# A change to a kernel

A Trainium2 kernel in raw Bass. Each change is traced through the code before it is run; then its result is given, and at the end why.

## The inputs

From the reference program:

~~~python
kernel_name = 'mk_hybrid_d2_jaxref_r8_d2ea3f'
~~~

The reference program's inputs, by name, type and shape:

~~~text
L0_attn_a_x: float32 [8, 256, 128]
L0_attn_a_W_dq: float32 [32, 128]
L0_attn_a_W_uq: float32 [128, 32]
L0_attn_a_W_dkv: float32 [32, 128]
L0_attn_a_W_uk: float32 [128, 32]
L0_attn_a_W_uv: float32 [128, 32]
L0_attn_a_W_o: float32 [128, 128]
L0_attn_b_Wq: float32 [128, 128]
L0_attn_b_bq: float32 [128]
L0_attn_b_Wk: float32 [128, 128]
L0_attn_b_bk: float32 [128]
L0_attn_b_Wv: float32 [128, 128]
L0_attn_b_bv: float32 [128]
L0_attn_b_Wf: float32 [16, 128]
L0_attn_b_bf: float32 [16]
L0_attn_b_Wo: float32 [128, 128]
L0_attn_b_bo: float32 [128]
L0_ffn_w_gate: float32 [352, 128]
L0_ffn_w_up: float32 [352, 128]
L0_ffn_w_down: float32 [128, 352]
L1_attn_a_lmlg: float32 [128]
L1_attn_a_theta: float32 [128]
L1_attn_a_last_conv_init: float32 [128]
L1_attn_b_w_qkv: float32 [128, 3072]
L1_attn_b_w_gate: float32 [128, 1024]
L1_attn_b_w_out: float32 [1024, 128]
L1_ffn_wqkv: float32 [2, 128, 1536]
L1_ffn_q_scale: float32 [2, 64]
L1_ffn_k_scale: float32 [2, 64]
L1_ffn_wo: float32 [2, 512, 128]
L1_ffn_ln_g: float32 [2, 128]
L1_ffn_ln_b: float32 [2, 128]
L1_ffn_w1: float32 [2, 128, 682]
L1_ffn_b1: float32 [2, 682]
L1_ffn_w2: float32 [2, 341, 128]
L1_ffn_b2: float32 [2, 128]
~~~

## The kernel

This version passes the check below. Parts that the changes do not touch are left out, as marked.

~~~python
from contextlib import ExitStack
import numpy as np
import concourse.bass as bass
from concourse import mybir
F32 = mybir.dt.float32
BF16 = mybir.dt.bfloat16
U32 = mybir.dt.uint32
ALU = mybir.AluOpType
ACT = mybir.ActivationFunctionType
AX = mybir.AxisListType
P = 128
NB = 8
NT = 2
T = NT * P
C = 128
# ... lines 16 to 22 left out
AH, AHD, KVL, QL = 16, 8, 32, 32
# ... lines 24 to 28 left out
FH, FHD = 8, 64
F_UNITS = 6
HID = 341
FCH = 114
FROWS = [FCH, FCH, HID - 2 * FCH]
# ... lines 34 to 40 stand in the diff
                 (f"ln_g{_l}", 1), (f"ln_b{_l}", 1), (f"b1_{_l}", 6), (f"b2_{_l}", C)]
G_LAYOUT = [("wqkvG", 3 * LH * LHD), ("wgG", LH * LHD), ("woG", 8 * C)]
def pack_views(tensor, layout):
    views, at = {}, 0
# ... lines 45 to 56 left out
COUNTS = {
# ... lines 58 to 64 left out
    "ffn4": {
        "dve_chain": 14, "quant_chain": 9, "var_ready": 1, "rstd_ready": 1, "xh_ready": 1,
        "xq_ready": 1, "xT_psum": 1, "xT_ready": 1, "gu_ready": NT, "silu_ready": NT, "h_ready": NT,
        "hq_ready": 1, "hqT_psum": NT, "hqT_ready": NT, "down_ready": 1, "down_used": 1,
    },
    "forget": {
        "dve_chain": 21, "var_ready": 1, "rstd_ready": 1, "xh_ready": 1,
        "stage_ready": 1, "xT_psum": 1, "xT_ready": 1, "c_proj": NT, "c_act": NT, "c_y": 1,
        "yT_psum": 1, "yT_ready": 1, "down_ready": 1, "down_used": 1,
# ... lines 74 to 80 stand in the diff
        "yT_psum": NT, "yT_ready": NT, "down_ready": 1, "down_used": 1, "shift_done": 32,
    },
    "mlp": {
        "dve_chain": 9, "hvar_ready": 1, "hrstd_ready": 1, "hn_ready": 1, "xT_psum": 1, "xT_ready": 1,
        "ag_ready": NCH, "gelu_ready": NCH, "f_ready": NCH, "down_ready": 1, "down_used": 1,
    },
    "lin": {
        "dve_chain": 5 + 2 * GROUPS, "var_ready": 1, "rstd_ready": 1, "xh_ready": 1,
        "stage_ready": 1, "xT_psum": 1, "xT_ready": 1, "p_ready": 16, "p_used": 16, "phi_done": 8,
        "lin_s": LH, "lin_st": LH, "lin_av": GROUPS, "lin_y": GROUPS,
        "yT_psum": 4, "yT_ready": 4, "down_ready": 1, "down_used": 1,
    },
}
COUNTS["mlp_last"] = dict(COUNTS["mlp"], dve_chain=15, var_ready=1, rstd_ready=1, xh_ready=1)
# ... lines 95 to 101 stand in the diff
CREDITS = {"xT_ready": 1, "misc_used": 1, "exp_ready": 4, "pt_ready": 2, "pt_copied": 2,
           "pv_done": 2, "o_used": 1, "h_ready": 2, "down_used": 1, "hqT_psum": 1,
           "shift_done": 16, "f_ready": 3, "p_used": 4, "phi_done": 2, "lin_st": 2, "lin_av": 2, "lin_y": 2}
NAMES = sorted({n for c in COUNTS.values() for n in c})
class Val:
    def __init__(self, sems, plan, at_stage):
        self.sems, self.counts = sems, COUNTS[plan[at_stage]]
        self.base = {n: CREDITS.get(n, 0) + NB * sum(COUNTS[k].get(n, 0) for k in plan[:at_stage])
                     for n in NAMES}
    def at(self, name, i, k):
        assert self.base[name] + k > 0 or (isinstance(i, int) and i * self.counts[name] + self.base[name] + k > 0), (name, k)
        return i * self.counts.get(name, 0) + self.base[name] + k
    def before(self, name):
        return self.base[name]
class Chain:
    def __init__(self, eng, val, name, i):
        self.eng, self.val, self.name, self.i, self.n = eng, val, name, i, 0
    def mark(self, ins):
        self.n += 1
        ins.then_inc(self.val.sems[self.name], 1)
        return self.n
    def wait(self, n):
        self.eng.wait_ge(self.val.sems[self.name], self.val.at(self.name, self.i, n))
    def link(self, ins):
        self.wait(self.mark(ins))
    def close(self):
        want = self.val.counts.get(self.name, 0)
        assert self.n == want, (self.name, self.n, want)
def build(nc, x, out, consts, w, plan):
    with ExitStack() as ctx:
        def sb(name, shape, dt=F32):
            return ctx.enter_context(nc.sbuf_tensor(name, shape, dt))
        sems = {n: ctx.enter_context(nc.semaphore(n)) for n in NAMES}
# ... lines 135 to 138 left out
        bank = [ctx.enter_context(nc.psum_tensor(f"bank{n}", [P, 512], F32)) for n in range(8)]
# ... lines 140 to 170 left out
        X = sb("X", [P, NB, NT, C])
# ... lines 172 to 182 left out
        ident = sb("ident", [P, P])
        identb = sb("identb", [P, P], BF16)
        masks = tmp["masks"]
        maskb = sb("maskb", [P, 2, 512], BF16)
# ... lines 187 to 195 left out
        nmax = sb("nmax", [P, A_UNITS, 4])
        prob = sb("prob", [P, 2, 512])
# ... lines 198 to 222 left out
        f_at = pack_views(packF, F_LAYOUT)
# ... lines 224 to 226 left out
        hT = sb("hT", [P, T])
        sq = tmp["sq"]; ssq = sb("ssq", [P, NT, 16, 1]); inv = sb("inv", [P, NT, 16, 1])
        t1 = tmp["t1"]; t2 = tmp["t2"]
        qk = sq
        qTF = tmp["qTF"]; vF = sb("vF", [P, NT, FH * FHD])
        denF = sb("denF", [P, NT, FH, 1]); rdenF = sb("rdenF", [P, NT, FH, 1])
        yF = tmp["yF"]; yTF = tmp["yTF"]
        nmaxF = sb("nmaxF", [P, F_UNITS, 4])
# ... lines 235 to 242 left out
        keysZ = tmp["keysG"]
# ... lines 244 to 262 left out
        layer = [sum(k == "win" for k in plan[:n + 1]) % 2 ^ 1 for n in range(len(plan))]
# ... lines 264 to 269 left out
        def _(sp):
            credit(sp, "shift_done")
            sp.dma_start(X[:], x).then_inc(x_loaded, 16)
            sp.wait_ge(setup_pool, 1)
            for dst, src in weight_loads:
                sp.dma_start(dst[:] if not isinstance(dst, bass.AP) else dst, src).then_inc(w_loaded, 16)
            for n, kind in enumerate(plan):
                if kind == "conv":
                    sp.wait_ge(sems["xh_ready"], vals[n - 2].at("xh_ready", NB - 1, 1))
# ... lines 279 to 282 left out
                with sp.Fori(0, NB) as i:
                    sp.wait_ge(sems["shift_done"], v.at("shift_done", i, 0))
                    sp.sem_inc(shift_started, 1)
                    sp.wait_ge(sems["down_used"], v.at("down_used", i, 1))
# ... lines 287 to 290 left out
            with sp.Fori(0, NB) as i:
                sp.wait_ge(sems["xh_ready"], v.at("xh_ready", i, 1))
                sp.sem_inc(shift_started, 1)
                sp.dma_start(out[:, bass.ds(i, 1)], X[:, bass.ds(i, 1)]).then_inc(out_stored, 16)
            sp.wait_ge(out_stored, 16 * NB)
        @block.gpsimd
        def _(pool):
# ... lines 298 to 305 left out
            pool.memset(hT[:], 0.0).then_inc(setup_pool, 1)
# ... lines 307 to 309 left out
            for n, kind in enumerate(plan):
                v = vals[n]
                if kind == "conv":
                    pool.wait_ge(setup_dve, N_SETUP)
                    pool.wait_ge(setup_act, 4)
                    pool.memset(keysZ[:], 0.0).then_inc(setup_pool, 1)
                if "lin" in plan[n + 1:n + 2]:
                    pool.wait_ge(sems["down_used"], v.before("down_used"))
                    pool.memset(keysZ[:, 4:8], 0.0).then_inc(setup_pool, 1)
# ... lines 319 to 321 left out
                def stage_copy(i):
                    ready = ANNOUNCES.get(plan[n - 1], "xh_ready")
                    pool.wait_ge(sems[ready], vals[n - 1].at(ready, i, 1))
                    pool.wait_ge(sems["xT_ready"], v.at("xT_ready", i, 0))
# ... lines 326 to 335 stand in the diff
                    if kind == "win":
                        rope_pool(i)
# ... lines 338 to 340 left out
                    if kind not in ("win", "mlp"):
                        rstd_of_batch(i)
        @block.vector
        def _(dve):
            def settle():
                dve.memset(scratch[:], 0.0)
            def normalise(v, i, ch):
# ... lines 348 to 354 left out
                dve.tensor_scalar(var[:], mv[:, :, 1], EPS, None, ALU.add).then_inc(sems["var_ready"], 1)
                dve.wait_ge(sems["rstd_ready"], v.at("rstd_ready", i, 1))
# ... lines 357 to 365 stand in the diff
                dve.wait_ge(sems["pv_done"], v.at("pv_done", i, u - 1))
                dve.tensor_copy(probT[:, u % 2], bank[4 + u % 2][:]).then_inc(sems["pt_copied"], 1)
            def attn_a(v, i):
                ch = Chain(dve, v, "dve_chain", i)
# ... lines 370 to 376 stand in the diff
                o = bank[7][:, 0:NT * AH * 9].rearrange("p (t h d) -> p t h d", t=NT, d=9)
                ch.link(dve.reciprocal(rden[:], o[:, :, :, 8:9]))
                y = yA[:].rearrange("p t (h d) -> p t h d", d=8)
                ch.mark(dve.tensor_tensor(y[:, 0], o[:, 0, :, 0:8], rden[:, 0].broadcast_to([P, AH, 8]), ALU.mult))
                dve.tensor_tensor(y[:, 1], o[:, 1, :, 0:8], rden[:, 1].broadcast_to([P, AH, 8]), ALU.mult).then_inc(sems["o_used"], 1)
                dve.wait_ge(sems["o_used"], v.at("o_used", i, 1))
                ch.link(dve.tensor_tensor(X[:, i], X[:, i], yA[:], ALU.add))
# ... lines 384 to 406 left out
            def residual(v, i, ch, src):
                dve.wait_ge(sems["down_ready"], v.at("down_ready", i, 1))
                dve.tensor_tensor(X[:, i].rearrange("p t c -> p (t c)"), X[:, i].rearrange("p t c -> p (t c)"),
                                  src, ALU.add).then_inc(sems["down_used"], 1)
                dve.wait_ge(sems["down_used"], v.at("down_used", i, 1))
                normalise(v, i, ch)
            def ffn4_x(v, i, vin):
                ch = Chain(dve, v, "quant_chain", i)
                dve.wait_ge(sems["xh_ready"], vin.at("xh_ready", i, 1))
                dve.wait_ge(sems["xT_ready"], v.at("xT_ready", i, 0))
                quantise([xq[:].rearrange("p (n k) -> p n k", k=FBL)], XH[:, i].rearrange("p t c -> p (t c)"),
                         NT * C // FBL, ch.link).then_inc(sems["xq_ready"], 1)
                ch.close()
            def ffn4_h(v, i, ch):
                for t in range(NT):
                    dve.wait_ge(sems["silu_ready"], v.at("silu_ready", i, t + 1))
                    dve.tensor_tensor(h[:, t], silu[:, t], bank[2 * t + 1][:, 0:FI], ALU.mult).then_inc(sems["h_ready"], 1)
                dve.wait_ge(sems["h_ready"], v.at("h_ready", i, NT))
                dve.wait_ge(sems["hqT_psum"], v.at("hqT_psum", i, 0))
                quantise([hq[:, t, 0:FI].rearrange("p (n k) -> p n k", k=FBL) for t in range(NT)],
                         h[:].rearrange("p t f -> p (t f)"), NT * FI // FBL, ch.link).then_inc(sems["hq_ready"], 1)
            def forget_step(v, s):
# ... lines 429 to 453 left out
                dve.tensor_tensor(yC[:].rearrange("p t (h d) -> p (t h) d", d=8), cnum[:].rearrange("p (c d) -> p c d", d=8),
                                  cden[:].rearrange("p (c o) -> p c o", o=1).broadcast_to([P, hd, 8]), ALU.mult).then_inc(sems["c_y"], 1)
                residual(v, s, ch, bank[3][:, 0:T])
                ch.close()
            def conv_step(v, i, vin):
# ... lines 459 to 461 left out
                ch.mark(dve.tensor_tensor(m2[:], cim[:], s_im[:], ALU.mult))
                ch.mark(dve.tensor_tensor(m3[:], cre[:], s_im[:], ALU.mult))
                ch.link(dve.tensor_tensor(m4[:], cim[:], s_re[:], ALU.mult))
                ch.mark(dve.tensor_tensor(m1[:], m1[:], m2[:], ALU.subtract))
                ch.link(dve.tensor_tensor(s_im[:], m3[:], m4[:], ALU.add))
                ch.link(dve.tensor_tensor(s_re[:], m1[:], XH[:, i], ALU.add))
                ch.link(dve.tensor_tensor(m2[:], s_re[:], XH[:, i], ALU.mult))
# ... lines 469 to 514 stand in the diff
                dve.wait_ge(sems["shift_done"], vin.at("shift_done", i, 32))
                dve.wait_ge(sems["down_used"], vin.at("down_used", i, 1))
                settle()
# ... lines 518 to 525 left out
                dve.tensor_scalar(hvar[:], mv[:, :, 1], EPS, None, ALU.add).then_inc(sems["hvar_ready"], 1)
                dve.wait_ge(sems["hrstd_ready"], v.at("hrstd_ready", i, 1))
                dve.wait_ge(sems["xT_ready"], v.at("xT_ready", i, 0))
# ... lines 529 to 534 left out
                for c in range(NCH):
                    n = FROWS[c]
                    dve.wait_ge(sems["gelu_ready"], v.at("gelu_ready", i, c + 1))
                    dve.scalar_tensor_tensor(ff[0:n, c], bank[c][0:n, 0:T], b1s[0:n, l, c:c + 1], gl[0:n, c], ALU.add,
                                             ALU.mult).then_inc(sems["f_ready"], 1)
                dve.wait_ge(sems["down_ready"], v.at("down_ready", i, 1))
                dve.tensor_tensor(XH[:, i].rearrange("p t c -> p (t c)"), XH[:, i].rearrange("p t c -> p (t c)"),
                                  bank[3][:, 0:T], ALU.add).then_inc(sems["down_used"], 1)
                if last:
                    dve.wait_ge(sems["down_used"], v.at("down_used", i, 1))
# ... lines 545 to 547 left out
            def lin(v, i):
# ... lines 549 to 560 left out
                for s in range(LH + 4):
                    if s < LH:
                        dve.wait_ge(sems["lin_s"], v.at("lin_s", i, s + 1))
                        dve.wait_ge(sems["lin_av"], v.at("lin_av", i, s // 2 - 1))
                        dve.tensor_tensor(ST[:, s % 4], bank[4 + s % 2][:, 0:3 * P], maskG[:], ALU.mult).then_inc(sems["lin_st"], 1)
                    if s >= 4 and s % 2 == 0:
# ... lines 567 to 573 left out
                        for c in range(4):
                            hh, t = 2 * g + c // 2, c % 2
                            cols = slice(LHD * hh, LHD * hh + LHD)
# ... lines 577 to 582 left out
            dve.tensor_copy(identb[:], ident[:]).then_inc(setup_dve, 1)
            dve.tensor_copy(maskb[:], masks[:]).then_inc(setup_dve, 1)
# ... lines 585 to 589 left out
            dve.tensor_tensor(kblk[:], keff[:].rearrange("p (o l) -> p o l", o=1).broadcast_to([P, AH, KVL]),
                              blk[:].rearrange("p (h o) -> p h o", o=1).broadcast_to([P, AH, KVL]), ALU.mult).then_inc(setup_dve, 1)
            dve.wait_ge(setup_pe, 3)
            dve.tensor_scalar(qproj[:], bank[2][:], float(AHD) ** -0.5, None, ALU.mult).then_inc(setup_dve, 1)
# ... lines 594 to 633 left out
            for n, kind in enumerate(plan):
                v = vals[n]
                if kind == "ffn4":
                    vin = vals[n - 1]
                    vin = vals[n - 1]
                    def ffn4_batch(i, last):
# ... lines 640 to 644 left out
                        ch.close()
                    ffn4_x(v, 0, vin)
                    with dve.Fori(0, NB - 1) as i:
                        ffn4_batch(i, False)
# ... lines 649 to 656 stand in the diff
                        mlp(v, i, layer[n], vals[n - 1], kind == "mlp_last")
                    continue
                if kind == "lin":
                    dve.wait_ge(setup_pool, 13)
                    with dve.Fori(0, NB) as i:
# ... lines 662 to 677 left out
        def _(act):
            credit(act, "xT_ready", "misc_used", "exp_ready")
            def take(v, i, k, dst, src):
                act.wait_ge(sems["misc_ready"], v.at("misc_ready", i, k))
                act.activation(dst, src, ACT.Copy).then_inc(sems["misc_used"], 1)
            def take_xT(v, i, src):
                act.wait_ge(sems["xT_psum"], v.at("xT_psum", i, 1))
                act.activation(xT[:], src[:, 0:T], ACT.Copy).then_inc(sems["xT_ready"], 1)
            def attn_a(v, i):
                take_xT(v, i, bank[6])
                act.wait_ge(sems["misc_ready"], v.at("misc_ready", i, 1))
                for j in range(4):
                    rows_ = slice(KVL * j, KVL * j + KVL)
# ... lines 691 to 695 left out
                for u in range(A_UNITS):
                    _, heads, keys = attn_unit(u, 4)
# ... lines 698 to 702 left out
                    ins.then_inc(sems["exp_ready"], 1)
            def ffn4(v, i):
# ... lines 705 to 708 left out
                for t in range(NT):
                    act.wait_ge(sems["hqT_psum"], v.at("hqT_psum", i, t + 1))
                    act.activation(hqT[:, t].rearrange("p n c -> p (n c)"), bank[5 + t][:, 0:NCH * P],
                                   ACT.Copy).then_inc(sems["hqT_ready"], 1)
            def forget_act(v, s):
                take_xT(v, s, bank[6])
                for t in range(NT):
# ... lines 716 to 718 left out
                    act.activation(cE[:, t], bank[t][:, 0:2 * C], ACT.Exp)
                    act.activation(cR[:, t], bank[t][:, 0:2 * C], ACT.Relu)
                    act.activation(cV[:, s, t], bank[t][:, 2 * C:3 * C], ACT.Copy)
# ... lines 722 to 756 stand in the diff
                    n = FROWS[c]
                    act.wait_ge(sems["ag_ready"], v.at("ag_ready", i, c + 1))
                    act.activation(gl[0:n, c], bank[c][0:n, T:2 * T], ACT.Gelu, bias=b1s[0:n, l, 3 + c:4 + c]).then_inc(sems["gelu_ready"], 1)
            def lin(v, i):
# ... lines 761 to 775 left out
                for b in range(4):
                    act.wait_ge(sems["yT_psum"], v.at("yT_psum", i, b + 1))
                    act.activation(yTG[:, b // 2, 4 * (b % 2):4 * (b % 2) + 4], bank[b][:].rearrange("p (c k) -> p c k", k=P),
                                   ACT.Copy).then_inc(sems["yT_ready"], 1)
# ... lines 780 to 782 left out
            act.activation(lg[:], lg[:], ACT.Exp).then_inc(setup_act, 1)
            act.wait_ge(setup_act, 1)
            act.activation(gam[:], lg[:], ACT.Exp, scale=-1.0).then_inc(setup_act, 1)
# ... lines 786 to 788 left out
            for n, kind in enumerate(plan):
                v = vals[n]
                if kind == "attn_a":
                    with act.Fori(0, NB) as i:
                        attn_a(v, i)
                if kind == "ffn4":
                    with act.Fori(0, NB) as i:
                        ffn4(v, i)
                if kind == "forget":
                    for s in range(NB):
# ... lines 799 to 806 stand in the diff
                if kind == "lin":
                    with act.Fori(0, NB) as i:
                        lin(v, i)
        @block.tensor
        def _(pe):
# ... lines 812 to 822 left out
            for m in range(3):
                for n in range(NCH):
                    ins = pe.transpose(bank[5 + m][:, n * P:(n + 1) * P], wquant[:, (NCH * m + n) * P:(NCH * m + n + 1) * P], ident[:])
                ins.then_inc(setup_pe, 1)
            for l in range(2):
                for c in range(6):
                    lo, n = HID * (c // 3) + FCH * (c % 3), FROWS[c % 3]
                    ins = pe.matmul(bank[1][0:n, 6 * l + c:6 * l + c + 1], f_at[f"w1_{l}"][:, lo:lo + n], f_at[f"ln_b{l}"],
                                    start=True, stop=True)
# ... lines 832 to 848 stand in the diff
                        pe.wait_ge(sems["pt_copied"], v.at("pt_copied", i, u - 1))
                        for n in range(4):
                            ins = pe.transpose(bank[4 + u % 2][:, n * P:(n + 1) * P], prob[:, u % 2, n * P:(n + 1) * P], ident[:])
                        ins.then_inc(sems["pt_ready"], 1)
                    if s >= 3:
                        u = s - 3
                        t, heads, keys = attn_unit(u, groups)
                        pe.wait_ge(sems["pt_copied"], v.at("pt_copied", i, u + 1))
                        for n in range(4):
                            h, kt = heads[n * P // keys], n % (keys // P)
                            o, val, first = values(h, t, kt, u, n)
# ... lines 860 to 895 stand in the diff
                pe.wait_ge(sems["hn_ready"], v.at("hn_ready", i, 1))
                pe.transpose(bank[4][:, 0:P], hn[:, 0], ident[:])
                pe.transpose(bank[4][:, P:T], hn[:, 1], ident[:]).then_inc(sems["xT_psum"], 1)
                pe.wait_ge(sems["xT_ready"], v.at("xT_ready", i, 1))
                for c in range(NCH):
                    n = FROWS[c]
                    pe.wait_ge(sems["f_ready"], v.at("f_ready", i, c - 2))
                    for m in range(2):
                        lo = HID * m + FCH * c
                        ins = pe.matmul(bank[c][0:n, m * T:(m + 1) * T], w1s[:, l, lo:lo + n], xT[:], start=True, stop=True)
                    ins.then_inc(sems["ag_ready"], 1)
                pe.wait_ge(sems["down_used"], v.at("down_used", i, 0))
# ... lines 908 to 915 left out
            def lin(v, i):
                transpose_stage(v, i, bank[6])
                wg, wq_ = g_at["wgG"], g_at["wqkvG"]
                for n in range(16):
                    pe.wait_ge(sems["p_used"], v.at("p_used", i, n - 3))
                    if n < 8:
                        for m in range(2):
                            lo = 1024 * (n // 4) + P * (2 * (n % 4) + m)
# ... lines 924 to 931 left out
                pe.wait_ge(sems["down_used"], v.at("down_used", i, 0))
# ... lines 933 to 958 left out
                for t in range(NT):
                    pe.wait_ge(sems["yT_ready"], v.at("yT_ready", i, 2 * t + 2))
# ... lines 961 to 964 left out
            def ffn4(v, i):
                pe.wait_ge(sems["xq_ready"], v.at("xq_ready", i, 1))
                pe.transpose(bank[4][:, 0:P], xq[:, 0:P], ident[:])
                pe.transpose(bank[4][:, P:T], xq[:, P:T], ident[:]).then_inc(sems["xT_psum"], 1)
                pe.wait_ge(sems["xT_ready"], v.at("xT_ready", i, 1))
# ... lines 970 to 979 left out
                pe.wait_ge(sems["down_used"], v.at("down_used", i, 0))
# ... lines 981 to 986 left out
            def forget_pe(v, s):
# ... lines 988 to 994 left out
                for t in range(NT):
                    ins = pe.transpose(bank[2][:, t * P:(t + 1) * P], yC[:, t], ident[:])
                ins.then_inc(sems["yT_psum"], 1)
                pe.wait_ge(sems["yT_ready"], v.at("yT_ready", s, 1))
                pe.wait_ge(sems["down_used"], v.at("down_used", s, 0))
                for t in range(NT):
                    pe.matmul(bank[3][:, t * P:(t + 1) * P], ones1[:], bo[:], start=True, stop=False)
                    ins = pe.matmul(bank[3][:, t * P:(t + 1) * P], yT[:, t * P:(t + 1) * P], woTb[:], start=False, stop=True)
# ... lines 1003 to 1012 stand in the diff
                transpose_stage(v, i, bank[6])
                pe.wait_ge(sems["o_used"], v.at("o_used", i, 0))
                pe.matmul(bank[7][:, 0:T], wdkvT4[:].rearrange("p j l -> p (j l)"), xT[:], start=True, stop=True).then_inc(sems["misc_ready"], 1)
# ... lines 1016 to 1024 left out
                taken(v, i, 6)
                def scores(h, t, keys):
                    return qT[:, h // 4, t * P:(t + 1) * P], ckvZ[:, h % 4, 0:keys]
# ... lines 1028 to 1034 stand in the diff
                    pe.wait_ge(sems[name], v.before(name))
                if kind == "attn_a":
                    with pe.Fori(0, NB) as i:
                        attn_a(v, i)
                if kind == "ffn4":
                    with pe.Fori(0, NB) as i:
                        ffn4(v, i)
                if kind == "forget":
# ... lines 1043 to 1050 stand in the diff
                if kind == "lin":
                    pe.wait_ge(g_loaded, 16)
                    with pe.Fori(0, NB) as i:
                        lin(v, i)
def tile_tokens(a):
    return np.ascontiguousarray(a.reshape(NB, NT, P, C).transpose(2, 0, 1, 3))
def pack(layout, parts):
    out = np.zeros((P, sum(n for _, n in layout)), np.float32)
    at = 0
# ... lines 1060 to 1072 left out
def constants():
# ... lines 1074 to 1094 left out
    rope = np.stack([8.0 * cos * scale, 8.0 * sin * scale, cos / scale, sin / scale], 1)
    rope = rope.reshape(NT, P, 4, FHD).transpose(1, 0, 2, 3)
    more = {"masks_f": mf, "mask_g": mg, "rope": rope}
# ... lines 1098 to 1140 left out
~~~

## The check

Each version is built for the chip and then run in the instruction-level simulator with its race detector on. The run must end, and the outputs must be finite and agree with the reference within bounds. A version can fail by a data race, a semaphore race, a deadlock, NaN or inf, wrong values, a read of memory that it has not written, or a refusal by the build. The simulator fills memory that was never written with NaN and refuses most reads of bytes that still belong to an earlier tile. The race detector takes semaphore waits and drains, with what follows from them, as order. Queue order serves between TensorE's matmuls and transposes, except in the row-tile case below; on another engine it does not order a compute instruction's write after an earlier compute instruction's read, whatever the distance. It also counts as data races, when nothing orders them, two engines on one PSUM bank and 32-partition quadrant, reads included; two matmuls from different row tiles of one tiling mode into one bank and quadrant; and two Pool instructions in which different Q7 cores both read or both write the same 16 partitions, the cores being counted from each operand's start partition. A wait on an engine's compute instruction covers its earlier compute instructions. Most reads of SBUF or PSUM bytes last written under another tensor's name are refused, padding included.

## Change 1, to the kernel above

~~~diff
--- before.py
+++ after.py
@@ -34,7 +34,7 @@
 LH, LHD = 16, 64
 GROUPS = LH // 2
 A_UNITS = 12
-WBANKS = [(0, 1, 2), (3, 6, 7)]
+F_SCORE_BANKS, F_QK_BANKS = 2, (2, 3)
 F_LAYOUT = []
 for _l in range(2):
     F_LAYOUT += [(f"wqkv{_l}", 3 * FH * FHD), (f"wo{_l}", 4 * C), (f"w1_{_l}", 2 * HID), (f"w2_{_l}", 3 * C),
@@ -74,7 +74,8 @@
     },
     "conv": {"dve_chain": 14, "var_ready": 1, "rstd_ready": 1, "xh_ready": 1},
     "win": {
-        "dve_chain": 3, "stage_ready": 1, "xT_psum": 1, "xT_ready": 1, "qkv_ready": NT, "sq_ready": NT,
+        "dve_chain": 1, "ssq_chain": NT, "stage_ready": 1, "xT_psum": 1, "xT_ready": 1, "qk_psum": NT, "sq_ready": NT,
+        "v_psum": NT, "v_ready": NT,
         "ssq_ready": NT, "inv_ready": NT, "rope_ready": NT, "rope_sum": NT, "qk_ready": NT,
         "qkT_psum": NT, "qkT_ready": NT, "s_ready": F_UNITS, "max_ready": F_UNITS, "exp_ready": F_UNITS,
         "pt_ready": F_UNITS, "pt_copied": F_UNITS, "pv_done": F_UNITS, "y_ready": NT,
@@ -95,7 +96,7 @@
 PSUM_READ = {"norm0": [], "attn_a": ["exp_ready", "pt_copied", "misc_used", "o_used"],
              "ffn4": ["xT_ready", "hqT_ready", "h_ready", "down_used"],
              "forget": ["xT_ready", "c_act", "yT_ready", "down_used"], "conv": [],
-             "win": ["exp_ready", "pt_copied", "y_ready", "yT_ready", "down_used"],
+             "win": ["exp_ready", "pt_copied", "y_ready", "yT_ready", "v_ready", "down_used"],
              "mlp": ["xT_ready", "f_ready", "down_used"], "mlp_last": ["xT_ready", "f_ready", "down_used"],
              "lin": ["lin_st", "lin_y", "yT_ready", "down_used"]}
 ANNOUNCES = {"mlp": "down_used", "win": "down_used"}
@@ -326,10 +327,10 @@
                     pool.tensor_copy(xst[:], XH[:, i]).then_inc(sems["stage_ready"], 1)
                 def rope_pool(i):
                     for t in range(NT):
+                        pool.wait_ge(sems["rope_ready"], v.at("rope_ready", i, t + 1))
+                        pool.tensor_tensor(t1[:, t], t1[:, t], t2[:, t], ALU.add).then_inc(sems["rope_sum"], 1)
                         pool.wait_ge(sems["ssq_ready"], v.at("ssq_ready", i, t + 1))
                         pool.tensor_tensor(inv[:, t, :, 0], ssq[:, t, :, 0], mhalf[:, 0:16], ALU.pow).then_inc(sems["inv_ready"], 1)
-                        pool.wait_ge(sems["rope_ready"], v.at("rope_ready", i, t + 1))
-                        pool.tensor_tensor(t1[:, t], t1[:, t], t2[:, t], ALU.add).then_inc(sems["rope_sum"], 1)
                 with pool.Fori(0, NB) as i:
                     if kind in STAGED:
                         stage_copy(i)
@@ -357,9 +358,9 @@
                 ch.mark(dve.tensor_scalar(XH[:, i, 0], X[:, i, 0], mv[:, 0, 0:1], rstd[:, 0:1], ALU.subtract, ALU.mult))
                 dve.tensor_scalar(XH[:, i, 1], X[:, i, 1], mv[:, 1, 0:1], rstd[:, 1:2], ALU.subtract,
                                   ALU.mult).then_inc(sems["xh_ready"], 1)
-            def attn_max(v, i, u, heads, keys, out_):
+            def attn_max(v, i, u, heads, keys, out_, banks):
                 dve.wait_ge(sems["s_ready"], v.at("s_ready", i, u + 1))
-                dve.tensor_reduce(out_[:, u, 0:heads], bank[u % 4][:].rearrange("p (h k) -> p h k", k=keys),
+                dve.tensor_reduce(out_[:, u, 0:heads], bank[u % banks][:].rearrange("p (h k) -> p h k", k=keys),
                                   AX.X, ALU.max, negate=True).then_inc(sems["max_ready"], 1)
             def attn_copy(v, i, u):
                 dve.wait_ge(sems["pt_ready"], v.at("pt_ready", i, u + 1))
@@ -370,7 +371,7 @@
                 for s in range(A_UNITS + 2):
                     if s < A_UNITS:
                         _, heads, keys = attn_unit(s, 4)
-                        attn_max(v, i, s, len(heads), keys, nmax)
+                        attn_max(v, i, s, len(heads), keys, nmax, 4)
                     if s >= 2:
                         attn_copy(v, i, s - 2)
                 dve.wait_ge(sems["pv_done"], v.at("pv_done", i, A_UNITS))
@@ -469,46 +470,68 @@
                 ch.link(dve.tensor_tensor(X[:, i], X[:, i], m2[:], ALU.add))
                 normalise(v, i, ch)
                 ch.close()
-            def rope_half(bk, kind_, l, t, lo):
-                a = bk[:].rearrange("p (h d) -> p h d", d=FHD)
-                o = t2[:, t, lo:lo + 512].rearrange("p (h d) -> p h d", d=FHD)
+            def rope_part(v, i, l, t, m):
+                if m == 0:
+                    dve.wait_ge(sems["qk_psum"], v.at("qk_psum", i, t + 1))
+                def heads(a):
+                    return a.rearrange("p (h d) -> p h d", d=FHD)
+                a, cols = heads(bank[F_QK_BANKS[m]][:]), slice(512 * m, 512 * m + 512)
+                dve.tensor_tensor(heads(t1[:, t, cols]), a, rope[:, l, t, 2 * m:2 * m + 1].broadcast_to([P, FH, FHD]), ALU.mult)
                 for half in range(2):
                     d, e = slice(32 * half, 32 * half + 32), slice(32 - 32 * half, 64 - 32 * half)
-                    tab = rope[:, l, t, kind_:kind_ + 1, d].broadcast_to([P, FH, 32])
-                    ins = dve.tensor_tensor(o[:, :, d], a[:, :, e], tab, ALU.mult)
-                return ins
-            def win(v, i, l):
+                    tab = rope[:, l, t, 2 * m + 1:2 * m + 2, d].broadcast_to([P, FH, 32])
+                    ins = dve.tensor_tensor(heads(t2[:, t, cols])[:, :, d], a[:, :, e], tab, ALU.mult)
+                if m == 1:
+                    ins.then_inc(sems["rope_ready"], 1)
+            def norms(v, i, t, ch):
+                dve.wait_ge(sems["sq_ready"], v.at("sq_ready", i, t + 1))
+                ch.link(dve.tensor_reduce(ssq[:, t], sq[:, t].rearrange("p (h d) -> p h d", d=FHD), AX.X, ALU.add))
+                dve.tensor_scalar(ssq[:, t], ssq[:, t], 1e-24, None, ALU.max).then_inc(sems["ssq_ready"], 1)
+            def scaled(v, i, t):
+                dve.wait_ge(sems["inv_ready"], v.at("inv_ready", i, t + 1))
+                dve.wait_ge(sems["rope_sum"], v.at("rope_sum", i, t + 1))
+                dve.tensor_tensor(qk[:, t].rearrange("p (h d) -> p h d", d=FHD), t1[:, t].rearrange("p (h d) -> p h d", d=FHD),
+                                  inv[:, t].broadcast_to([P, 16, FHD]), ALU.mult).then_inc(sems["qk_ready"], 1)
+            def win_first(v, l):
+                sch = Chain(dve, v, "ssq_chain", 0)
+                for t in range(NT):
+                    rope_part(v, 0, l, t, 0)
+                    rope_part(v, 0, l, t, 1)
+                    norms(v, 0, t, sch)
+                for t in range(NT):
+                    scaled(v, 0, t)
+                sch.close()
+            def win(v, i, l, more):
                 ch = Chain(dve, v, "dve_chain", i)
-                for t in range(NT):
-                    bq, bk = bank[WBANKS[t][0]], bank[WBANKS[t][1]]
-                    dve.wait_ge(sems["sq_ready"], v.at("sq_ready", i, t + 1))
-                    ch.link(dve.tensor_reduce(ssq[:, t], sq[:, t].rearrange("p (h d) -> p h d", d=FHD), AX.X, ALU.add))
-                    dve.tensor_scalar(ssq[:, t], ssq[:, t], 1e-24, None, ALU.max).then_inc(sems["ssq_ready"], 1)
-                    for m, bk_ in enumerate((bq, bk)):
-                        dve.tensor_tensor(t1[:, t, 512 * m:512 * m + 512].rearrange("p (h d) -> p h d", d=FHD),
-                                          bk_[:].rearrange("p (h d) -> p h d", d=FHD),
-                                          rope[:, l, t, 2 * m:2 * m + 1].broadcast_to([P, FH, FHD]), ALU.mult)
-                    rope_half(bq, 1, l, t, 0)
-                    rope_half(bk, 3, l, t, 512).then_inc(sems["rope_ready"], 1)
-                for t in range(NT):
-                    dve.wait_ge(sems["inv_ready"], v.at("inv_ready", i, t + 1))
-                    dve.wait_ge(sems["rope_sum"], v.at("rope_sum", i, t + 1))
-                    dve.tensor_tensor(qk[:, t].rearrange("p (h d) -> p h d", d=FHD), t1[:, t].rearrange("p (h d) -> p h d", d=FHD),
-                                      inv[:, t].broadcast_to([P, 16, FHD]), ALU.mult).then_inc(sems["qk_ready"], 1)
+                n = i + 1
+                sch = Chain(dve, v, "ssq_chain", n)
                 for s in range(F_UNITS + 2):
                     if s < F_UNITS:
                         _, heads, keys = attn_unit(s, 2)
-                        attn_max(v, i, s, len(heads), keys, nmaxF)
+                        attn_max(v, i, s, len(heads), keys, nmaxF, F_SCORE_BANKS)
                     if s >= 2:
                         attn_copy(v, i, s - 2)
+                    if more:
+                        if s in (1, 4):
+                            rope_part(v, n, l, s // 4, 0)
+                        if s in (2, 5):
+                            rope_part(v, n, l, s // 4, 1)
+                        if s in (3, 6):
+                            norms(v, n, s // 6, sch)
+                        if s == 6:
+                            scaled(v, n, 0)
+                if more:
+                    sch.close()
                 dve.wait_ge(sems["pv_done"], v.at("pv_done", i, F_UNITS))
                 ch.link(dve.reciprocal(rdenF[:], denF[:]))
                 for t in range(NT):
                     dve.tensor_tensor(yF[:, t].rearrange("p (h d) -> p h d", d=FHD), bank[6 + t][:].rearrange("p (h d) -> p h d", d=FHD),
                                       rdenF[:, t].broadcast_to([P, FH, FHD]), ALU.mult).then_inc(sems["y_ready"], 1)
+                if more:
+                    scaled(v, n, 1)
                 dve.wait_ge(sems["down_ready"], v.at("down_ready", i, 1))
                 dve.tensor_tensor(XH[:, i].rearrange("p t c -> p (t c)"), XH[:, i].rearrange("p t c -> p (t c)"),
-                                  bank[0][:, 0:T], ALU.add).then_inc(sems["down_used"], 1)
+                                  bank[6][:, 0:T], ALU.add).then_inc(sems["down_used"], 1)
                 ch.close()
             def mlp(v, i, l, vin, last):
                 ch = Chain(dve, v, "dve_chain", i)
@@ -649,8 +672,10 @@
                     ffn4_batch(NB - 1, True)
                     continue
                 if kind == "win":
-                    with dve.Fori(0, NB) as i:
-                        win(v, i, layer[n])
+                    win_first(v, layer[n])
+                    with dve.Fori(0, NB - 1) as i:
+                        win(v, i, layer[n], True)
+                    win(v, NB - 1, layer[n], False)
                     continue
                 if kind.startswith("mlp"):
                     with dve.Fori(0, NB) as i:
@@ -722,35 +747,57 @@
                     act.activation(cEf[:, t], bank[t][:, 3 * C:CQ], ACT.Exp, scale=-1.0).then_inc(sems["c_act"], 1)
                 act.wait_ge(sems["yT_psum"], v.at("yT_psum", s, 1))
                 act.activation(yT[:], bank[2][:, 0:T], ACT.Copy).then_inc(sems["yT_ready"], 1)
-            def win(v, i):
+            def shifted(v, i):
                 act.wait_ge(sems["xT_psum"], v.at("xT_psum", i, 1))
-                act.activation(hT[0:64, :], bank[4][0:64, 0:T], ACT.Copy)
-                act.activation(hT[64:128, 1:T], bank[4][64:128, 0:T - 1], ACT.Copy).then_inc(sems["xT_ready"], 1)
-                for t in range(NT):
-                    bq, bk, bv = (bank[n] for n in WBANKS[t])
-                    act.wait_ge(sems["qkv_ready"], v.at("qkv_ready", i, t + 1))
-                    act.activation(sq[:, t, 0:512], bq[:], ACT.Square)
-                    act.activation(sq[:, t, 512:1024], bk[:], ACT.Square)
-                    act.activation(vF[:, t], bv[:], ACT.Copy).then_inc(sems["sq_ready"], 1)
-                for t in range(NT):
-                    act.wait_ge(sems["qkT_psum"], v.at("qkT_psum", i, t + 1))
-                    act.activation(qTF[:, :, t * P:(t + 1) * P], bank[4][:].rearrange("p (h c) -> p h c", c=P), ACT.Copy)
-                    for j in range(2):
-                        rows_ = slice(64 * j, 64 * j + 64)
-                        ins = act.activation(keysZ[rows_, 0:4, j, t * P:(t + 1) * P],
-                                             bank[5][rows_].rearrange("p (h c) -> p h c", c=P), ACT.Copy)
-                    ins.then_inc(sems["qkT_ready"], 1)
+                act.activation(hT[0:64, :], bank[2][0:64, 0:T], ACT.Copy)
+                act.activation(hT[64:128, 1:T], bank[2][64:128, 0:T - 1], ACT.Copy).then_inc(sems["xT_ready"], 1)
+            def squares(v, i, t):
+                act.wait_ge(sems["qk_psum"], v.at("qk_psum", i, t + 1))
+                for m in range(2):
+                    ins = act.activation(sq[:, t, 512 * m:512 * m + 512], bank[F_QK_BANKS[m]][:], ACT.Square)
+                ins.then_inc(sems["sq_ready"], 1)
+            def take_qkT(v, i, t):
+                act.wait_ge(sems["qkT_psum"], v.at("qkT_psum", i, t + 1))
+                act.activation(qTF[:, :, t * P:(t + 1) * P], bank[2 * t][:].rearrange("p (h c) -> p h c", c=P), ACT.Copy)
+                for j in range(2):
+                    rows_ = slice(64 * j, 64 * j + 64)
+                    ins = act.activation(keysZ[rows_, 0:4, j, t * P:(t + 1) * P],
+                                         bank[2 * t + 1][rows_].rearrange("p (h c) -> p h c", c=P), ACT.Copy)
+                ins.then_inc(sems["qkT_ready"], 1)
+            def take_values(v, i):
+                for t in range(NT):
+                    act.wait_ge(sems["v_psum"], v.at("v_psum", i, t + 1))
+                    act.activation(vF[:, t], bank[4 + t][:], ACT.Copy).then_inc(sems["v_ready"], 1)
+            def win_first(v):
+                shifted(v, 0)
+                for t in range(NT):
+                    squares(v, 0, t)
+                take_qkT(v, 0, 0)
+                take_values(v, 0)
+                take_qkT(v, 0, 1)
+            def win(v, i, more):
+                n = i + 1
+                if more:
+                    shifted(v, n)
                 for u in range(F_UNITS):
                     t, heads, keys = attn_unit(u, 2)
                     act.wait_ge(sems["max_ready"], v.at("max_ready", i, u + 1))
                     act.wait_ge(sems["pt_ready"], v.at("pt_ready", i, u - 1))
-                    for n, hh in enumerate(heads):
-                        ins = act.activation(prob[:, u % 2, n * keys:(n + 1) * keys], bank[u % 4][:, n * keys:(n + 1) * keys],
-                                             ACT.Exp, bias=nmaxF[:, u, n:n + 1], accum_out=denF[:, t, hh])
+                    for m, hh in enumerate(heads):
+                        ins = act.activation(prob[:, u % 2, m * keys:(m + 1) * keys],
+                                             bank[u % F_SCORE_BANKS][:, m * keys:(m + 1) * keys],
+                                             ACT.Exp, bias=nmaxF[:, u, m:m + 1], accum_out=denF[:, t, hh])
                     ins.then_inc(sems["exp_ready"], 1)
+                    if more and u in (0, 4):
+                        squares(v, n, u // 4)
+                if more:
+                    take_qkT(v, n, 0)
+                    take_values(v, n)
                 for t in range(NT):
                     act.wait_ge(sems["yT_psum"], v.at("yT_psum", i, t + 1))
-                    act.activation(yTF[:, t].rearrange("p c k -> p (c k)"), bank[4 + t][:], ACT.Copy).then_inc(sems["yT_ready"], 1)
+                    act.activation(yTF[:, t].rearrange("p c k -> p (c k)"), bank[6 + t][:], ACT.Copy).then_inc(sems["yT_ready"], 1)
+                if more:
+                    take_qkT(v, n, 1)
             def mlp(v, i, l):
                 take_xT(v, i, bank[4])
                 for c in range(NCH):
@@ -799,8 +846,10 @@
                         forget_act(v, s)
                 if kind == "win":
                     act.wait_ge(setup_pool, 12)
-                    with act.Fori(0, NB) as i:
-                        win(v, i)
+                    win_first(v)
+                    with act.Fori(0, NB - 1) as i:
+                        win(v, i, True)
+                    win(v, NB - 1, False)
                 if kind.startswith("mlp"):
                     with act.Fori(0, NB) as i:
                         mlp(v, i, layer[n])
@@ -832,17 +881,19 @@
             ins.then_inc(setup_pe, 1)
             pe.wait_ge(setup_dve, N_SETUP)
             credit(pe, "pt_ready", "pv_done", "hqT_psum", "lin_av")
-            def attention(v, i, units, groups, mask, scores, values):
+            def attention(v, i, units, groups, banks, mask, scores, values, between=None):
                 for s in range(units + 3):
                     if s < units:
                         t, heads, keys = attn_unit(s, groups)
-                        pe.wait_ge(sems["exp_ready"], v.at("exp_ready", i, s - 3))
-                        pe.matmul(bank[s % 4][:], identb[:], mask[:, t], start=True, stop=True)
+                        pe.wait_ge(sems["exp_ready"], v.at("exp_ready", i, s + 1 - banks))
+                        pe.matmul(bank[s % banks][:], identb[:], mask[:, t], start=True, stop=True)
                         for n, h in enumerate(heads):
                             q, k = scores(h, t, keys)
-                            ins = pe.matmul(bank[s % 4][:, n * keys:(n + 1) * keys], q, k, start=False, stop=True,
+                            ins = pe.matmul(bank[s % banks][:, n * keys:(n + 1) * keys], q, k, start=False, stop=True,
                                             skip_group_check=True)
                         ins.then_inc(sems["s_ready"], 1)
+                    if between:
+                        between(s)
                     if 2 <= s < units + 2:
                         u = s - 2
                         pe.wait_ge(sems["exp_ready"], v.at("exp_ready", i, u + 1))
@@ -860,36 +911,62 @@
                             ins = pe.matmul(o, probT[:, u % 2, n * P:(n + 1) * P], val, start=first,
                                             stop=(kt == keys // P - 1), skip_group_check=True)
                         ins.then_inc(sems["pv_done"], 1)
-            def win(v, i, l):
-                transpose_stage(v, i, bank[4])
-                pe.wait_ge(sems["down_used"], v.at("down_used", i, 0))
-                for t in range(NT):
-                    for m in range(3):
-                        ins = pe.matmul(bank[WBANKS[t][m]][:], hT[:, t * P:(t + 1) * P], f_at[f"wqkv{l}"][:, 512 * m:512 * m + 512],
-                                        start=True, stop=True)
-                    ins.then_inc(sems["qkv_ready"], 1)
-                for t in range(NT):
-                    pe.wait_ge(sems["qk_ready"], v.at("qk_ready", i, t + 1))
-                    if t:
-                        pe.wait_ge(sems["qkT_ready"], v.at("qkT_ready", i, t))
-                    for c in range(8):
-                        ins = pe.transpose(bank[4 + c // 4][:, (c % 4) * P:(c % 4 + 1) * P], qk[:, t, c * P:(c + 1) * P], ident[:])
-                    ins.then_inc(sems["qkT_psum"], 1)
+            def project_qk(v, i, l, t):
+                if t == 0:
+                    pe.wait_ge(sems["xT_ready"], v.at("xT_ready", i, 1))
+                else:
+                    pe.wait_ge(sems["rope_ready"], v.at("rope_ready", i, 1))
+                    pe.wait_ge(sems["sq_ready"], v.at("sq_ready", i, 1))
+                for m in range(2):
+                    ins = pe.matmul(bank[F_QK_BANKS[m]][:], hT[:, t * P:(t + 1) * P], f_at[f"wqkv{l}"][:, 512 * m:512 * m + 512],
+                                    start=True, stop=True)
+                ins.then_inc(sems["qk_psum"], 1)
+            def transpose_qk(v, i, t):
+                pe.wait_ge(sems["qk_ready"], v.at("qk_ready", i, t + 1))
+                for c in range(8):
+                    ins = pe.transpose(bank[2 * t + c // 4][:, (c % 4) * P:(c % 4 + 1) * P], qk[:, t, c * P:(c + 1) * P], ident[:])
+                ins.then_inc(sems["qkT_psum"], 1)
+            def project_values(l):
+                for t in range(NT):
+                    pe.matmul(bank[4 + t][:], hT[:, t * P:(t + 1) * P], f_at[f"wqkv{l}"][:, 1024:1536],
+                              start=True, stop=True).then_inc(sems["v_psum"], 1)
+            def win_first(v, l):
+                transpose_x(v, 0, bank[2])
+                for t in range(NT):
+                    project_qk(v, 0, l, t)
+                transpose_qk(v, 0, 0)
+                project_values(l)
+                transpose_qk(v, 0, 1)
+            def win(v, i, l, more):
+                n = i + 1
                 pe.wait_ge(sems["qkT_ready"], v.at("qkT_ready", i, NT))
+                pe.wait_ge(sems["v_ready"], v.at("v_ready", i, NT))
                 def scores(h, t, keys):
                     return qTF[:, h // 2, t * P:(t + 1) * P], keysZ[:, h // 2, h % 2, 0:keys]
                 def values(h, t, kt, u, n):
                     return bank[6 + t][:, h * FHD:(h + 1) * FHD], vF[:, kt, h * FHD:(h + 1) * FHD], u in (0, 2) and n == 0
-                attention(v, i, F_UNITS, 2, maskFb, scores, values)
+                def between(s):
+                    if more and s == 0:
+                        transpose_x(v, n, bank[2])
+                    if more and s in (1, 4):
+                        project_qk(v, n, l, s // 4)
+                    if s == 3:
+                        pe.wait_ge(sems["down_used"], v.at("down_used", i, 0))
+                attention(v, i, F_UNITS, 2, F_SCORE_BANKS, maskFb, scores, values, between)
+                if more:
+                    transpose_qk(v, n, 0)
+                    project_values(l)
                 for t in range(NT):
                     pe.wait_ge(sems["y_ready"], v.at("y_ready", i, t + 1))
                     for c in range(4):
-                        ins = pe.transpose(bank[4 + t][:, c * P:(c + 1) * P], yF[:, t, c * P:(c + 1) * P], ident[:])
+                        ins = pe.transpose(bank[6 + t][:, c * P:(c + 1) * P], yF[:, t, c * P:(c + 1) * P], ident[:])
                     ins.then_inc(sems["yT_psum"], 1)
-                for t in range(NT):
-                    pe.wait_ge(sems["yT_ready"], v.at("yT_ready", i, t + 1))
+                if more:
+                    transpose_qk(v, n, 1)
+                pe.wait_ge(sems["yT_ready"], v.at("yT_ready", i, NT))
+                for t in range(NT):
                     for c in range(4):
-                        ins = pe.matmul(bank[0][:, t * P:(t + 1) * P], yTF[:, t, c], f_at[f"wo{l}"][:, c * C:(c + 1) * C],
+                        ins = pe.matmul(bank[6][:, t * P:(t + 1) * P], yTF[:, t, c], f_at[f"wo{l}"][:, c * C:(c + 1) * C],
                                         start=(c == 0), stop=(c == 3))
                 ins.then_inc(sems["down_ready"], 1)
             def mlp(v, i, l):
@@ -1003,10 +1080,12 @@
                 ins.then_inc(sems["down_ready"], 1)
             def taken(v, i, k):
                 pe.wait_ge(sems["misc_used"], v.at("misc_used", i, k))
-            def transpose_stage(v, i, dst):
+            def transpose_x(v, i, dst):
                 pe.wait_ge(sems["stage_ready"], v.at("stage_ready", i, 1))
                 pe.transpose(dst[:, 0:P], xst[:, 0], ident[:])
                 pe.transpose(dst[:, P:T], xst[:, 1], ident[:]).then_inc(sems["xT_psum"], 1)
+            def transpose_stage(v, i, dst):
+                transpose_x(v, i, dst)
                 pe.wait_ge(sems["xT_ready"], v.at("xT_ready", i, 1))
             def attn_a(v, i):
                 taken(v, i, 0)
@@ -1028,7 +1107,7 @@
                 def values(h, t, kt, u, n):
                     o = (t * AH + h) * 9
                     return bank[7][:, o:o + 9], vaug[:, kt, h], u == 0 and n == 0
-                attention(v, i, A_UNITS, 4, maskb, scores, values)
+                attention(v, i, A_UNITS, 4, 4, maskb, scores, values)
             for n, kind in enumerate(plan):
                 v = vals[n]
                 for name in PSUM_READ[plan[n - 1]] if n else ():
@@ -1043,8 +1122,10 @@
                     for s in range(NB):
                         forget_pe(v, s)
                 if kind == "win":
-                    with pe.Fori(0, NB) as i:
-                        win(v, i, layer[n])
+                    win_first(v, layer[n])
+                    with pe.Fori(0, NB - 1) as i:
+                        win(v, i, layer[n], True)
+                    win(v, NB - 1, layer[n], False)
                 if kind.startswith("mlp"):
                     with pe.Fori(0, NB) as i:
                         mlp(v, i, layer[n])
~~~

### Trace

1. Hunks in order.
- Constants: `WBANKS` goes; `F_SCORE_BANKS, F_QK_BANKS = 2, (2, 3)`.
- `COUNTS["win"]`: `dve_chain` 1, new `ssq_chain`, `qk_psum`, `v_psum`, `v_ready` (2 each); `qkv_ready` goes.
- `PSUM_READ["win"]` gains `v_ready`.
- `rope_pool`: the `t1 + t2` add now precedes the `pow` into `inv`.
- DVE `attn_max` takes `banks`; `attn_a` passes 4.
- DVE `win` splits into `rope_part` (reads banks 2, 3; writes `t1`, `t2`), `norms` (`sq`, `ssq`), `scaled` (writes `qk`, the same tensor as `sq`) and `win_first`; batch i+1 work sits inside batch i; the residual reads `bank[6]`.
- DVE driver: `win_first`, `Fori(0, NB - 1)`, last batch apart.
- ACT: `shifted` (bank 2 to `hT`), `squares` (banks 2, 3 to `sq`), `take_qkT` (banks 2t, 2t+1), `take_values` (banks 4, 5 to `vF`); Exp reads `bank[u % 2]`; `yTF` comes from banks 6, 7. Driver as on DVE.
- PE `attention` takes `banks` and `between`.
- PE `win`: `project_qk`, `transpose_qk`, `project_values`, `win_first`; y transposes into 6, 7; down projection into 6.
- `transpose_x` is split from `transpose_stage`; PE `attn_a` passes 4; PE driver as above.

2. Counts. `dve_chain`: one link (`reciprocal`), so 1. `ssq_chain`: two links in `win_first` for batch 0, two at s = 3 and 6 for batch n, with `s // 6` = 0, 1. Over the stage that is 2 + 7·2 = 16 = NB·2. `qk_psum`, `sq_ready`, `rope_ready`, `qk_ready`, `qkT_psum`, `qkT_ready`, `v_psum`, `v_ready` likewise get 2 per batch; `s // 4` gives t = 0 for s = 1, 2 and t = 1 for s = 4, 5. Every `close()` assertion holds.

3. Score banks. With `banks` = 4 the wait is `s + 1 - 4 = s - 3`, the old value. With 2 it is `exp_ready` at `s - 1`, and `at(name, i, k)` is met by the k-th increment of batch i. At s = 2 that is k = 1, the Exp of unit 0, the last reader of bank 0; that Exp waited `max_ready`, so DVE's reduce is covered too. At s = 5, k = 4 is unit 3, bank 1. At s = 0, 1 the earlier readers of banks 0, 1 are `take_qkT(.., 0)`, closed by `pe.wait_ge(sems["qkT_ready"], v.at("qkT_ready", i, NT))`.

4. Banks 2 and 3 in `win_first`: do two engines read them together? PE `project_qk(v, 0, l, 0)` writes `bank[2]` then `bank[3]` and does `ins.then_inc(sems["qk_psum"], 1)`, reaching base + 1. Two readers wait on that one value:
- ACT `squares`: `act.wait_ge(sems["qk_psum"], v.at("qk_psum", i, t + 1))`, then Square of `bank[2][:]` and `bank[3][:]`.
- DVE `rope_part`, m = 0: `dve.wait_ge(sems["qk_psum"], v.at("qk_psum", i, t + 1))`, then three `tensor_tensor` reads of `bank[2]`, and with m = 1 three of `bank[3]`.

Both cover all 128 partitions, so all four quadrants.

5. Is there any other wait between those readers? DVE's order in `win_first` is `rope_part(v, 0, l, t, 0)`, `rope_part(v, 0, l, t, 1)`, `norms(v, 0, t, sch)`. The wait on `sq_ready` lives in `norms`, after the six bank reads. In the removed block `dve.wait_ge(sems["sq_ready"], ...)` stood before the reads of `bq` and `bk`, and that wait kept DVE off the banks until ACT had finished. On ACT, `win_first` waits only `setup_pool`, `xT_psum` and `qk_psum` before the squares; it never waits `rope_ready`. An earlier DVE wait cannot cover an ACT instruction that itself needs `qk_psum` base + 1, since the only DVE wait in between is on that same PE increment. Neither reader is ordered after the other. The Trainium skill, page "PSUM — Partial Sum Buffer", states that two engines on one bank and quadrant collide even when both only read, ScalarE against VectorE included, and the check counts this as a data race. It arises at batch 0, t = 0 of the first `win` stage.

6. The same pair on later trips. For t = 1 of batch 0, PE waits `rope_ready` 1 and `sq_ready` 1, writes, and raises `qk_psum` to base + 2; both readers are released together again. DVE's wait in `norms(.., 0, ..)` covers only the t = 0 squares. In the loop, t = 0 of batch n: ACT squares come after Exp u = 0; DVE `rope_part(v, n, l, 0, 0)` at s = 1 follows waits on `s_ready` units 0, 1 and `qk_psum`. Those PE instructions waited on `shifted` (`xT_ready`), which precedes the squares on ACT, so the pair is unordered here as well. For t = 1, DVE reads at s = 4, 5, while ACT's squares follow Exp u = 4, which waited `max_ready` for unit 4 only; that reduce precedes `rope_part` at s = 4 in DVE's stream. The conflict repeats in every batch through n = 7.

7. Deadlock in `win_first`? PE `transpose_x` needs `stage_ready`; ACT `shifted` needs `xT_psum`; `project_qk` t = 0 needs `xT_ready`. DVE gives `rope_ready` 1, then `ssq_ready` 1; Pool now waits in that order and gives `rope_sum`, `inv_ready`. `scaled` follows, then `transpose_qk`. No cycle forms before the race of step 5. The lines after `rope_pool(i)` in Pool's loop are left out.

8. Deadlock in the loop? PE s = 1 `project_qk` t = 0 waits `shifted(v, n)`, first on ACT. ACT squares after u = 0 wait that projection, which needs no Exp. PE s = 4 waits `rope_ready` (DVE s = 2) and `sq_ready`. DVE s = 4 waits `qk_psum` t = 1, which PE issues after the scores of unit 4, needing Exp u = 2 and so `max_ready` from DVE s = 2. ACT squares after u = 4 are then free. PE s = 3 waits `down_used` at (i, 0), the residual of batch i − 1, or the credit and earlier stages at i = 0. All these waits can be met.

9. Other reused memory, briefly.
- Bank 2 for `transpose_x(v, n, ..)`: last reader `take_qkT(.., 1)`, covered by the `qkT_ready` NT wait.
- Banks 4, 5 for `project_values`: last readers are the `attn_copy` of units 4, 5; PE waited `pt_copied` at `u + 1` = 6 at s = 8. `v_ready` NT precedes the next prob transposes.
- `vF`: `take_values` waits `v_psum`, a PE increment later than all value matmuls, and such a wait covers the earlier ones.
- Banks 6, 7: y transposes wait `y_ready` t + 1; the down matmuls wait `yT_ready` NT; the next value matmuls at s = 3 follow the `down_used` wait.
- `transpose_qk(v, n, 1)` into banks 2, 3 waits `qk_ready` 2, which follows the squares through `ssq_ready` and `inv_ready`, and the rope reads on DVE.
- `sq`: `scaled` writes after `inv_ready`, which follows the reduce.

No new tensors are allocated, and Pool touches no PSUM operand.

10. Weighing. Counts agree, no deadlock was found, and the reused banks of step 9 are closed by waits. The fault is the unordered pair of ACT `squares` and DVE `rope_part` on banks 2 and 3, both released by one `qk_psum` value. It lacks order on every schedule and is met in `win_first` of the first `win` stage, since earlier stages behave as before. The forecast is a data race as a PSUM bank conflict.

Verdict before the run: it fails with a data race (chance of passing: 3 in 100).

### Result

The version failed with a data race.

~~~text
PsumBankConflict: PSUM bank conflict (core 0): Activation READ(bank2) and the earlier DVE READ(bank2) both use PSUM bank 2, partitions 0-31, and nothing orders them: the earlier instruction is DVE instruction #1303 and engine Activation is only synchronized with DVE instructions through #1298.
Prior Instruction I-1763 : DVE TensorTensor out=[dt.float32@arena_ffn4_set+2080:[[4480, 128], [64, 8], [1, 32]]] in=[dt.float32@bank2_set:[[512, 128], [64, 8], [1, 32]], dt.float32@rope_set+96:[[1024, 128], [0, 8], [1, 32]]] op=AluOpType.mult 
Current Instruction I-3445 : ACT Activation wait:S[qk_psum]>=1 out=[dt.float32@arena_attn_set:[[2048, 128], [1, 512]]] in=[dt.float32@bank2_set:[[512, 128], [1, 512]], 0, 1, 0] func=ActivationFunctionType.Square 
~~~

## Trying a fix

Steps 4 to 6 found this. I-1763, DVE #1303, is a half-width `rope_part` read of `bank[2]`; I-3445, released by `qk_psum` >= 1, is the ACT Square. Activation knows DVE only through #1298. DVE needs the squares' `sq_ready` before its reads.

~~~diff
--- before.py
+++ after.py
@@ -474,4 +474,5 @@
                 if m == 0:
                     dve.wait_ge(sems["qk_psum"], v.at("qk_psum", i, t + 1))
+                    dve.wait_ge(sems["sq_ready"], v.at("sq_ready", i, t + 1))
                 def heads(a):
                     return a.rearrange("p (h d) -> p h d", d=FHD)
~~~

All six bank reads now follow both Squares, in `win_first` and in every loop trip; no count changes. The new risk is a deadlock at s = 4: `squares` for t = 1 follows Exp 4, which needs `max_ready` 5, already given at s = 4, and `pt_ready` 3, which needs only `exp_ready` 3 and an earlier `pt_copied`. No cycle appears. The arena layout is left out, so a hidden overlap between batches remains possible. Chance of passing: 86 in 100.

The patched version passed the check.

The run confirms that the added wait orders the pair and that the loop ends; chip behaviour is not shown, as the patched version was not run there. It cures the fault. Bank 2's rope reads now also wait for the Square of bank 3. A `rope_ready` wait before `squares` would be another place; it was not run. The forecast's "needs only" is false: at s = 4 `project_qk` first waits `rope_ready` 1 and `sq_ready` 1.

## Why change 1 failed

The rule is the check's: two engines on one PSUM bank and quadrant need order, reads included. Before the change the `sq_ready` wait stood ahead of DVE's reads of `bq` and `bk` and protected them. A chip would be harmed when the reads overlap: the Trainium skill, page "PSUM — Partial Sum Buffer", reports a collision error and wrong read data for ScalarE against VectorE reads on trn2. This kernel on a chip: not run.

The trace in hindsight. Steps 4 and 5 decided it, and they hold. Step 6 found the same fault on later trips; no failing run shows those, and the added wait orders them too. One sentence of step 6 is false in part: of "those PE instructions" only `project_qk` waits `xT_ready`, while the scores of units 0 and 1 are issued before that wait. The pair is unordered all the same. Step 7 noted left-out Pool lines; the failing run stopped at the race, so it does not test steps 7 to 9, though the patched version keeps their lines and passes.

To carry over. When a wait is moved or replaced while a stage is split for pipelining, list every engine that reads or writes each PSUM bank. Two engines on one bank and 32-partition quadrant need an order between them, and two readers released by the same producer semaphore do not get one from it.
